# A change to a kernel

A Trainium2 kernel in raw Bass. Each change is traced through the code before it is run; then its result is given, and at the end why.

## The inputs

From the reference program:

~~~python
kernel_name = 'mk_conv_attn_hybrid_d4_conv_nchw256_r2_224a0c'
~~~

The reference program's inputs, by name, type and shape:

~~~text
x: float32 [4, 128, 32, 32]
L0_conv_theta_w: float32 [64, 128]
L0_conv_theta_b: float32 [64]
L0_conv_phi_w: float32 [64, 128]
L0_conv_phi_b: float32 [64]
L0_conv_g_w: float32 [64, 128]
L0_conv_g_b: float32 [64]
L0_conv_w_w: float32 [128, 64]
L0_conv_w_b: float32 [128]
L0_conv_gamma: float32 [128]
L0_conv_beta: float32 [128]
L1_conv_experts: float32 [8, 128, 128, 3, 3]
L1_conv_w_r1: float32 [128, 32]
L1_conv_b_r1: float32 [32]
L1_conv_w_r2: float32 [32, 8]
L1_conv_b_r2: float32 [8]
L1_conv_w_f1: float32 [16, 32]
L1_conv_b_f1: float32 [32]
L1_conv_w_f2: float32 [32, 1]
L1_conv_b_f2: float32 [1]
L2_attn_W_attn: float32 [128, 384]
L2_attn_W_proj: float32 [128, 128]
L2_ffn_attention_mask: float32 [8, 1, 1, 2048]
L2_ffn_wr: float32 [128, 1]
L2_ffn_br: float32 [1]
L2_ffn_w1: float32 [128, 512]
L2_ffn_b1: float32 [512]
L2_ffn_w2: float32 [512, 128]
L2_ffn_b2: float32 [128]
L3_attn_Wcq: float32 [128, 48]
L3_attn_q_norm_w: float32 [48]
L3_attn_Wq_nope: float32 [48, 512]
L3_attn_Wq_rope: float32 [48, 512]
L3_attn_Wckv: float32 [128, 32]
L3_attn_kv_norm_w: float32 [32]
L3_attn_Wk_nope: float32 [32, 512]
L3_attn_Wv: float32 [32, 512]
L3_attn_Wk_rope: float32 [128, 32]
L3_attn_W_imp: float32 [128, 1]
L3_attn_Wsel_k: float32 [128, 1024]
L3_attn_Wsel_v: float32 [128, 512]
L3_attn_Wwin_k: float32 [128, 1024]
L3_attn_Wwin_v: float32 [128, 512]
L3_attn_Wgate: float32 [128, 3]
L3_attn_Wproj: float32 [512, 128]
L3_ffn_gate_w: float32 [128, 8]
L3_ffn_gate_b: float32 [8]
L3_ffn_w1: float32 [8, 128, 512]
L3_ffn_b1: float32 [8, 512]
L3_ffn_w2: float32 [8, 512, 128]
L3_ffn_b2: float32 [8, 128]
~~~

## The kernel

This version passes the check below. Parts that the changes do not touch are left out, as marked.

~~~python
import itertools
import numpy as np
import concourse.bass as bass
from concourse import mybir
from contextlib import ExitStack
F32 = mybir.dt.float32
F32R = mybir.dt.float32r
BF16 = mybir.dt.bfloat16
U32 = mybir.dt.uint32
ALU = mybir.AluOpType
ACT = mybir.ActivationFunctionType
AX = mybir.AxisListType
B, C, HW, N = 4, 128, 32, 1024
NT = N // 128
TT = B * NT
HALF = 512
# ... lines 17 to 48 left out
CHUNKS = ((0, 4), (4, TAPS))
def stage_conv(nc, keep, P, T, ident, lohi, below, tri, identb, both, d):
    with ExitStack() as ctx:
# ... lines 52 to 123 left out
        jobs = [(b, n) for b in range(B) for n in range(len(CHUNKS))]
        with nc.Block() as block:
# ... lines 126 to 203 left out
            def _(pe):
# ... lines 205 to 297 left out
                def turn(b):
# ... lines 299 to 504 left out
HEADS_AT = 96
# ... lines 506 to 549 left out
class Course:
    def __init__(self):
# ... lines 552 to 554 left out
        self.tiles.sort(key=lambda t: (t[0], t[1]))
        self.first = [[t[0] for t in self.tiles].index(p) for p in pairs]
        self.final = [f + 2 * p + 1 for p, f in enumerate(self.first)]
        self.adds = []
        for p in pairs:
            f = self.first[p]
            for k in range(f + 1, self.final[p] + 1):
                q0, w = self.tiles[k][2:4]
# ... lines 563 to 574 left out
        jobs, uses = of("tx", "qk", "v", "far"), of("score", "turn")
# ... lines 576 to 580 left out
        self.bank = {st: n % 3 for n, st in enumerate(jobs)}
# ... lines 582 to 590 left out
def stage_attn2(nc, keep, PS, P, T, ident, identb, masks, turned, d, rows_in):
    with ExitStack() as ctx:
# ... lines 593 to 600 left out
        KS = [sb("KS%d" % x, [128, H2, N], F32R) for x in range(2)]
# ... lines 602 to 606 left out
        RT, RQ, RL = sb("RT", [128, PAIR2]), sb("RQ", [128, 2, PAIR2 // 32]), sb("RL", [128, 2, PAIR2])
# ... lines 608 to 614 left out
        ring = lambda st: P[course.bank[st]]
        turning = lambda st: P[course.turn_bank[st]]
        COPIES = 12 * 16
        def after(eng, *events):
            values = {}
            for name, st in filter(None, events):
                values[name] = max(count[name][st], values.get(name, 0))
            for name, value in values.items():
                eng.wait_ge(s[name], value)
# ... lines 624 to 631 left out
        with nc.Block() as block:
# ... lines 633 to 637 left out
                    after(sp, ("reduced", ("qk", b, w, 1)), b > 1 and ("scored", ("score", b - 2, len(tiles) - 1, 0)))
# ... lines 639 to 649 left out
            def _(pool):
                def add(b, n):
                    p, q0, w, one, other = course.adds[n]
                    total = KT[:, p % 2, :, q0:q0 + w]
                    first = n == 0 or course.adds[n - 1][0] != p
                    before = ("sum", b, p - 2) if p > 1 else ("sum", b - 1, p + 2) if b else None
# ... lines 656 to 670 left out
            def _(pe):
                def keep_clock():
                    for _ in range(40):
                        nc.tensor.matmul(P[7][:, 0:384], identb[:, :], masks.rearrange("p a n -> p (a n)"), start=True, stop=True)
# ... lines 675 to 693 left out
                def far_scores(st):
# ... lines 695 to 700 left out
                    bank, diagonal, rows = ring(st), c0 + w == (i + 1) * 128, slice(0, HEADS_AT)
# ... lines 702 to 708 left out
                def turn_maxima(st):
                    _, b, p = st
                    old = course.before_in_turn[st]
# ... lines 712 to 716 left out
                def key_major(st):
                    _, b, k, part = st
                    p, c, q0, w, masked = tiles[k]
                    old = course.before_in_turn[st]
                    after(pe, old and ("taken", old), k == course.first[p] and part == 0 and ("taken", ("turn", b, p)))
                    each, whole, rows = HALF // w, masked and w == 128, slice(0, HEADS_AT + H2)
# ... lines 723 to 732 left out
                def values(st):
                    _, b, k = st
                    p, c, q0, w, _ = tiles[k]
                    before = ("project", b, p - 2) if p > 1 else ("project", b - 1, p + 2) if b else None
# ... lines 737 to 788 left out
            def _(act):
# ... lines 790 to 797 left out
                def round_product(st):
# ... lines 799 to 802 left out
                    nc.scalar.activation(HI[:, w, half * HALF:(half + 1) * HALF], ring(st), ACT.Copy).then_inc(s["copied"], 1)
                def keep_values(st):
                    _, b, half = st
                    after(act, ("filled", st), b > 1 and ("weighed", ("value", b - 2, len(tiles) - 1)))
                    nc.scalar.activation(V[:, b % 2, 4 * half:4 * half + 4, :].rearrange("p t c -> p (t c)"), ring(st), ACT.Copy)\
                        .then_inc(s["copied"], 1)
# ... lines 809 to 814 left out
                def exponentials(st):
                    _, b, k, part = st
                    old = course.tile_before(b, k)
# ... lines 818 to 837 left out
            def _(dve):
# ... lines 839 to 864 left out
                def low_part(st):
# ... lines 866 to 868 left out
                    nc.vector.tensor_tensor(LO[:, w, cols], ring(st), HI[:, w, cols].bitcast(F32), ALU.subtract)\
                        .then_inc(s["reduced"], 1)
                def far_maxima(st):
# ... lines 872 to 877 left out
                    nc.vector.tensor_reduce(out, ring(st)[:, 0:heads * w].rearrange("p (h n) -> p h n", h=heads), AX.X, ALU.max,
                                            negate=True).then_inc(s["reduced"], 1)
# ... lines 880 to 883 left out
                def normalise(st):
                    _, b, p = st
                    x, bank = p % 2, P[6 + p % 2]
                    before = ("project", b, p - 2) if p > 1 else ("project", b - 1, p + 2) if b else None
                    after(dve, ("summed", ("sum", b, p)), ("weighed", ("value", b, course.final[p])))
                    nc.vector.transpose(RT[:, :], bank[:, PAIR2:]).then_inc(s["by_query"], 1)
                    after(dve, ("by_query", st))
                    nc.vector.reciprocal(RQ[:, x, :], RT[:, :].rearrange("p (b r) -> p b r", r=32)[:, :, 0]).then_inc(s["inverted"], 1)
                    after(dve, ("inverted", st))
                    nc.vector.transpose(RL[:, x, :].rearrange("p (b r) -> p b r", r=32),
                                        RQ[:, x, :, None].broadcast_to([128, PAIR2 // 32, 32])).then_inc(s["by_row"], 1)
                    after(dve, ("by_row", st), before and ("projected", before))
                    nc.vector.tensor_tensor(YT[:, x, :], bank[:, 0:PAIR2], RL[:, x, :], ALU.mult).then_inc(s["normal"], 1)
                def residual(st):
# ... lines 898 to 900 left out
                    nc.vector.tensor_tensor(t, t, P[6 + p % 2][:, 0:PAIR2], ALU.add).then_inc(s["residual"], 1)
# ... lines 902 to 923 left out
F = 4 * C
KEEP2 = N // 2 - 1
def rank_tiles(sb):
    return {"row": sb("rk_row", [128, N]), "col": sb("rk_col", [128, NT]), "cnt": sb("rk_cnt", [128, 2, NT]),
            "junk": sb("rk_junk", [128, NT, N], BF16), "same": sb("rk_same", [128, NT, 128], BF16), "rank": sb("rk_rank", [128, NT]),
            "least": sb("rk_least", [128, NT]), "one": sb("rk_one", [128, 1], BF16)}
# ... lines 930 to 933 left out
        last = nc.tensor.transpose(banks[t // 4][:, t % 4 * 128:(t % 4 + 1) * 128], rk["row"][:, t * 128:(t + 1) * 128], ident[:, :])
# ... lines 935 to 947 left out
def rank_vector(nc, dve, s, b, rk, below):
    row, col, cnt, junk = rk["row"], rk["col"], rk["cnt"], rk["junk"]
# ... lines 950 to 978 left out
def stage_ffn3(nc, keep, PS, P, T, ident, upto_tri, d, slots, out):
    with ExitStack() as ctx:
# ... lines 981 to 991 left out
        RX = sb("RX", [128, 7, TT])
# ... lines 993 to 1017 left out
        with nc.Block() as block:
# ... lines 1019 to 1152 left out
            def _(act):
                def keep_tokens(e):
                    act.wait_ge(s["xt3_ready"], e + 1)
                    nc.scalar.activation(XT[:, e % 2, 0:HALF], P[0], ACT.Copy)
                    nc.scalar.activation(XT[:, e % 2, HALF:], P[1][:, 0:CAP - HALF], ACT.Copy).then_inc(s["xt3_copied"], 1)
# ... lines 1158 to 1163 left out
                def keep_beside(b):
                    nc.scalar.activation(XA[:, of(b), C:2 * C], T[:, of(b), :], ACT.Copy).then_inc(s["beside"], 1)
                def keep_turned(b):
                    for h in range(2):
# ... lines 1168 to 1170 left out
                        nc.scalar.activation(XC[:, b % 2, h * HALF:(h + 1) * HALF], P[h], ACT.Copy).then_inc(s["xc_ready"], 1)
# ... lines 1172 to 1199 left out
            def _(dve):
# ... lines 1201 to 1228 left out
                def shift(b):
                    sl, row = of(b), lambda n: RX[:, n, of(b)]
# ... lines 1231 to 1236 left out
                def choose(b):
                    sl, wide = of(b), lambda a: a[:, :, None].broadcast_to([128, NT, E3])
                    row = lambda n: RX[:, n, of(b)]
# ... lines 1240 to 1251 left out
                def place(b):
                    sl, row = of(b), lambda n: RX[:, n, of(b)]
# ... lines 1254 to 1261 left out
                    nc.vector.tensor_tensor(SC[:, sl], row(6), tok[:, sl], ALU.add).then_inc(s["slot_ready"], 1)
# ... lines 1263 to 1321 left out
QUAD = 4
NQ = H3 // QUAD
DH = 64
VD = 32
QR_, KR_ = 48, 32
# ... lines 1327 to 1329 left out
CKW = KR_ + VD
LATENT = 3 * N + KEEP3 + 8
def stage_middle(nc, keep, P, T, ident, lohi, below, tri, latents, d, ahead):
    with ExitStack() as ctx:
# ... lines 1334 to 1341 left out
        w1, b1 = sf("w1", [C, F]), sf("b1", [128, 4])
        w2, b2 = sf("w2", [128, 4, C]), sf("b2", [128, C])
# ... lines 1344 to 1347 left out
        jobs = [(m, half) for half in range(2) for m in range(4)]
# ... lines 1349 to 1351 left out
        CF, XS, row = sb("CF", [CKW + QR_, N]), sb("XS", [C, KEEP3]), rk["row"]
# ... lines 1353 to 1370 left out
        shared, rows, hidden = P[0:2], P[2:4], P[4:6]
        outs = (P[6], P[5])
        kept, earlier, earlier2 = P[7][:, 0:KEEP3], P[7][:, 256:256 + NT], P[7][:, 272:272 + NT]
        means, counts, totals = P[7][:, 288:291], P[7][:, 304:304 + NT], P[7][:, 304 + NT:304 + 2 * NT]
        with nc.Block() as block:
# ... lines 1376 to 1419 left out
            def _(pe):
                def feed_rows(b):
# ... lines 1422 to 1426 left out
                    for h in range(2):
                        nc.tensor.matmul(rows[h], wrr[:, :], FXCs[b % 2][:, halves[h]], start=True, stop=True).then_inc(f["row_ready"], 1)
# ... lines 1429 to 1453 left out
                def project(b):
# ... lines 1455 to 1466 left out
                    for h in range(2):
                        nc.tensor.matmul(rows[h], wimpr[:, :], XC[:, halves[h]], start=True, stop=True).then_inc(s["row_ready"], 1)
# ... lines 1469 to 1545 left out
            def _(act):
                def feed_rows(b):
                    if b:
                        act.wait_ge(f["rk"], (b - 1) * RANK_STEPS + 2)
                    for h in range(2):
                        act.wait_ge(f["row_ready"], b * 2 + h + 1)
                        nc.scalar.activation(frk["row"][:, halves[h]], rows[h], ACT.Identity, bias=br[:, 0:1]).then_inc(f["row_copied"], 1)
# ... lines 1553 to 1557 left out
                def projected(b):
# ... lines 1559 to 1565 left out
                    for h in range(2):
                        act.wait_ge(s["row_ready"], b * 2 + h + 1)
                        nc.scalar.activation(row[:, halves[h]], rows[h], ACT.Copy).then_inc(s["row_copied"], 1)
                def latent_rows(b):
# ... lines 1570 to 1575 left out
                    for half in range(2):
                        act.wait_ge(s["lt_ready"], b * 2 + half + 1)
                        nc.scalar.activation(CF[:, halves[half]], shared[half][0:CKW + QR_, :], ACT.Copy).then_inc(s["lt_copied"], 1)
                    for half in range(2):
                        act.wait_ge(s["ckt_ready"], b * 2 + half + 1)
                        nc.scalar.activation(CKS[:, halves[half]], hidden[half], ACT.Copy).then_inc(s["ckt_round"], 1)
# ... lines 1582 to 1585 left out
                for i in range(B + 1):
# ... lines 1587 to 1600 left out
                    if i:
                        act.wait_ge(s["xs_ready"], i)
                        nc.scalar.activation(XS[:, :], kept, ACT.Copy).then_inc(s["xs_copied"], 1)
# ... lines 1604 to 1725 left out
ZS = 6
ROWS = 3 * QUAD
REACH = 64
# ... lines 1729 to 1731 left out
    def __init__(self, events, credit=0):
        ahead = [key for key, early in events if early]
        self.at = {key: n for n, (key, _) in enumerate(events)}
        self.early = {key: n for n, key in enumerate(ahead)}
        self.total, self.credit, self.base = len(events), credit, credit + len(ahead)
# ... lines 1737 to 1749 left out
        assert key not in self.early or self.at[key] >= self.last_owned, key
        value = self.base + self.at[key] + 1 - self.total
        assert value >= 1, key
        return value
def attention_tiles():
    halves, per, tiles = range(N // HALF), HALF // 128, []
    for p in halves:
        own = [(2, (per * p + i) * 128, i * 128, min(128 + REACH, HALF - i * 128), 0) for i in range(per)]
        tiles.append(own[0::2] + ([(2, (per * p - 1) * 128, 0, REACH, 1)] if p else []) + own[1::2])
        tiles.append([(1, 0, 0, HALF, None), (1, 128, 0, HALF, None)])
    for p in halves:
        tiles.append([(0, j * 128, 0, HALF, None) for j in range(per * p)] +
# ... lines 1762 to 1768 stand in the diff
score.4.3
# ... lines 1770 to 1777 stand in the diff
score.8.0 far.0.0 value.6.6 value.7.7 value.8.8 far.1.0 far.1.1
score.9.0 far.2.0 far.2.1 far.2.2 turn.1.0 far.2.3
score.9.1 far.3.0 far.3.1 ysum.1 far.3.2
# ... lines 1781 to 1784 left out
score.11.3 double.k0 far.4.4 far.5.0 +load.own far.5.1 value.9.9 value.10.10 value.11.11 add.8 far.5.2 far.5.3 add.9 add.10 add.11 add.12 add.13 add.14 add.15
score.12.0 far.5.4 turn.1.1 far.5.5 join.4 far.6.0
score.12.1 far.6.1
# ... lines 1788 to 1796 stand in the diff
score.14.3
score.15.0 +rope.s far.7.2 far.7.3 turn.1.2
score.15.1 far.7.4 far.7.5 far.7.6
score.16.0 far.7.7 +tr.s +a.w1 join.7 +rope.w0 turn.1.3 +tr.w0 value.14.14 +rot.w1 value.15.15 value.16.16 +split.tr.s add.17 add.18 add.19 add.20
score.17.0
score.17.1
score.17.2 +a.q0 +split.tr.w0 +rot.q0
score.17.3 +rope.w1
# ... lines 1805 to 1811 stand in the diff
score.19.3
score.20.0
score.20.1 +near.0.2 +near.0.3 ysum.4
score.20.2
score.20.3 +near.1.0 +near.1.1
# ... lines 1817 to 1819 left out
score.21.3 +near.1.2 +rope.w2 +tr.w2 +rope.q1 +double.w1 project.4 +double.s +tr.q1 +double.w0 +near.1.3 +split.tr.w2 +split.tr.q1 value.19.19 add.22 value.20.20 add.23 value.21.21
score.22.0
score.22.1
score.22.2
score.22.3 +near.2.0 +near.2.1
# ... lines 1825 to 1831 stand in the diff
+score.2.0
+score.2.1
+score.3.0 +rope.w3 +v.vw.1 +rope.q2 ysum.5 +v.vs.0 +tr.w3 +split.tr.w3 +a.q3 +rot.q3 +double.w3 project.5 +value.0.0 +value.1.1 +value.2.2 +add.0 +add.1 +value.3.3 +add.2 +add.3 +add.4 +add.5 +add.6 +sum.0 +rope.q3 +norm.0
"""
class Plan:
    def __init__(self):
        by_z = attention_tiles()
        self.tiles = [(z, *t) for z, ts in enumerate(by_z) for t in ts]
        self.half = [z // 2 if z < 4 else z - 4 for z in range(ZS)]
        self.first = [sum(map(len, by_z[:z])) for z in range(ZS)]
        self.final = [f + len(ts) - 1 for f, ts in zip(self.first, by_z)]
        self.count = count = len(self.tiles)
        self.place, at = [], 0
# ... lines 1845 to 1854 left out
        for z in range(ZS):
            held = [None] * (HALF // REACH)
            for k in range(self.first[z], self.final[z] + 1):
                q0, w = self.tiles[k][3:5]
# ... lines 1859 to 1881 left out
    def needs(self, k):
        def of(k):
            z, x, c, q0, w, _ = self.tiles[k]
# ... lines 1885 to 1888 left out
        return of(k) - set().union(*(of(other) for other in range(self.first[z - (x == 1)], k)))
    def arrange(self):
        place = lambda arg: int(arg) if arg.isdigit() else arg
# ... lines 1892 to 1899 stand in the diff
            return [(key, early) for _, key, early in rows]
# ... lines 1901 to 1915 stand in the diff
        self.rotated = events("rope", "rot")
        events("rope_added", "rope")
        events("wk_round", "wk")
        events("wk_split", "wk")
        for name, parts in (("next", 7), ("own", 5)):
# ... lines 1921 to 1926 left out
        self.bank = {key: n % 3 for n, (key, _) in enumerate(self.jobs)}
        self.turn_bank = {key: 3 + n % 3 for n, (key, _) in enumerate(self.uses)}
        self.slot = {g: n % 2 for n, g in enumerate(st[2] for st in self.steps if st[1] == "a")}
    def value(self, name, key, q, at):
        places, count, times = self.sem[name]
        value = count.now(key, q) if places[key] <= at else count.past(key, q)
# ... lines 1933 to 1935 left out
    def all_of(self, name, passes):
        _, count, times = self.sem[name]
# ... lines 1938 to 1942 left out
    def before(events, key, q, same):
        names = [name for name, early in events if not Plan.left_out(q, early)]
        n = names.index(key)
        passed = [name for name, _ in events] if q is not None else names[:n + 1]
        return next((name for name in names[n - 1::-1] if n and same(name)),
                    next((name for name in passed[:passed.index(key):-1] if same(name)), None))
def first_loads(ahead, d, entry, g):
    XC, XS, WQ, WKW, WKS, WVW, WVS, _ = ahead
# ... lines 1951 to 1955 left out
def stage_heads(nc, keep, PS, P, T, ident, identb, masks, turned, latents, d, slots, emptied, ahead):
    with ExitStack() as ctx:
        def sb(name, shape, dt=F32):
            return ctx.enter_context(nc.sbuf_tensor("a3_" + name, shape, dt))
        QH, QL = sb("QH", [128, QUAD, N], F32R), sb("QL", [128, QUAD, N], F32R)
# ... lines 1961 to 1964 left out
        KS, KW = by_head[:, :, 0:KEEP3], by_head[:, :, KEEP3:]
        KSB = KSW[:, QUAD * SPAN:].rearrange("p (h n) -> p h n", h=QUAD)
        KWB = sb("KWB", [128, QUAD, N], F32R)
# ... lines 1968 to 1972 left out
        RT, RQ = sb("RT", [128, HALF]), sb("RQ", [128, HALF // 32])
# ... lines 1974 to 1976 left out
        CF = sb("CF", [CKW + QR_, N])
# ... lines 1978 to 1988 left out
        plan = Plan()
        steps, tiles = plan.steps, plan.tiles
        s = {n: keep.enter_context(nc.semaphore("a3_" + n)) for n in (*plan.sem, "ready", "projection", "rows")}
        keys, upper, vals = (K1, KS, KW), (K1B, KSB, KWB), (V1, VS, VW)
        ring = lambda key: P[plan.bank[key]]
        turning = lambda key: P[plan.turn_bank[key]]
        last_part = lambda k: ("score", k, plan.parts(k) - 1)
        tokens = lambda g: slice(2 * int(g[1:] or 0) * 128, (2 * int(g[1:] or 0) + 2) * 128)
        odd_even = lambda t, e, rows, cols: t[rows, e:QUAD:2, cols]
        consumer = {"a": "rope", "v": "copied", "tr": "reduced", "k1": "reduced", "near": "reduced", "far": "reduced"}
        def after(eng, q, at, *events):
            values = {}
            for name, key in filter(None, events):
                value = plan.value(name, key, q, at)
                if value is not None:
                    values[name] = max(value, values.get(name, 0))
            for name, value in values.items():
                eng.wait_ge(s[name], value if q is None else q * plan.a_pass(name) + value)
        def exp_of(k, q0=None, w=None):
# ... lines 2008 to 2020 left out
        with nc.Block() as block:
            @block.sync
            def _(sp):
                def load(name, g, b, q, at):
                    entry = latents[bass.ds(b, 1), :, :].rearrange("b p n -> (b p) n")
                    if name == "next":
                        if q is not None:
                            after(sp, q, at, ("filled", plan.jobs[-1][0]))
                            sp.wait_ge(s["ready"], 6)
                            for dst, src in first_loads(ahead, d, entry, g):
                                sp.dma_start(dst, src).then_inc(s["ld_next"], 16)
                    else:
                        after(sp, q, at, ("copied", ("v", "v1", 1)), ("copied", ("k1", 3)))
                        sp.wait_ge(s["ready"], 6)
                        for dst, src in ((CF[:, :], entry[0:CKW + QR_, N:2 * N]),
# ... lines 2036 to 2039 left out
                            sp.dma_start(dst, src).then_inc(s["ld_own"], 16)
                def double(name, q, at):
                    if name[0] == "k":
                        half = int(name[1])
                        after(sp, q, at, ("copied", ("k1", 2 * half + 1)))
                        cols, low, high = slice(half * HALF, half * HALF + HALF), K1, K1B
                    else:
                        after(sp, q, at, ("copied", ("tr", name)))
                        c = 256 * int(name[1]) if name[0] == "w" else 0
                        cols, low, high = slice(c, c + 256), {"w": KW, "s": KS}[name[0]], {"w": KWB, "s": KSB}[name[0]]
# ... lines 2050 to 2070 left out
            def _(pool):
                def rope(g, q, at):
# ... lines 2073 to 2075 left out
                    for c in (0, VD // 2):
                        other = VD // 2 - c
                        last = nc.gpsimd.tensor_tensor(TM[:, x, :, 32 + c:48 + c], r[:, :, 0, c:c + 16],
                                                       r[:, :, 1, other:other + 16], ALU.add)
                    last.then_inc(s["rope_added"], 1)
                def add(n, q, at):
                    z, k, q0, w, one, other = plan.adds[n]
# ... lines 2083 to 2086 left out
                    after(pool, q, at, ("taken", last_part(k)), first and ("scored", ("sum", (z - 2) % ZS)),
                          one is None and ("added", ("add", n - 1)))
                    one_in = total if one is None else exp_of(one, q0, w)
                    other_in = zero[:, 0:1, None].broadcast_to([128, QUAD, w]) if other is None else exp_of(other, q0, w)
# ... lines 2091 to 2097 stand in the diff
                        after(pool, q, at, ("y_added", ("ysum", 2 * p + 1)), ("proj_ready", ("project", 9 - z)))
                        nc.gpsimd.tensor_tensor(YT[:, :], YA[:, p, :], YB[:, :], ALU.add).then_inc(s["y_added"], 1)
                def one_pass(q):
                    for at, (ahead, what, *args) in enumerate(steps):
# ... lines 2102 to 2111 left out
                for x in (2, 1, 0):
                    pool.dma_start(upper[x][DH:DH + ROWS, :, :], d["branch_rows"][:, x, :, 0:upper[x].shape[2]]).then_inc(s["rows"], 16)
                one_pass(None)
                with nc.Fori(0, FINAL, engines=[pool.engine], hint_back_edge=True) as q:
                    one_pass(q)
                one_pass(FINAL)
            @block.tensor
            def _(pe):
# ... lines 2120 to 2131 stand in the diff
                        last = nc.tensor.matmul(ring(key)[:, j * 256:(j + 1) * 256], src[:, c:c + 128], w[:, :],
                                                start=True, stop=True)
# ... lines 2134 to 2140 stand in the diff
                            last = nc.tensor.transpose(ring(key)[:, c:c + 128], TM[:, plan.slot[g], j * QUAD + h:j * QUAD + h + 2, :]
                                                       .rearrange("p h c -> p (h c)"), ident[:, :])
# ... lines 2143 to 2156 stand in the diff
                        last = nc.tensor.matmul(ring(key)[:, t * 128:(t + 1) * 128], src[:, c:c + 128], w[:, :],
                                                start=True, stop=True)
                    last.then_inc(s["filled"], 1)
                def near_scores(key, q, at):
# ... lines 2161 to 2170 stand in the diff
                                                start=m == 0, stop=x == 1 and m == 1)
                    if x == 2:
                        add = masks[:, 1:3, :].rearrange("p a n -> p (a n)")[:, 256 - w:]
                        last = nc.tensor.matmul(bank[:, 0:2 * w].rearrange("p (m w) -> p m w", m=2), identb[:, :],
                                                add[:, None, :].broadcast_to([128, 2, w]), start=False, stop=True)
                    last.then_inc(s["filled"], 1)
                def far_scores(key, q, at):
# ... lines 2178 to 2184 stand in the diff
                                                K1[:, h0 + m, c0:c0 + w], start=m == 0, stop=not diagonal and m == heads - 1)
                    if diagonal:
                        ends = bank[:, 0:heads * w].rearrange("p (m w) -> p m w", m=heads)[:, :, w - 128:w]
                        last = nc.tensor.matmul(ends, identb[:, :], masks[:, 0, None, :].broadcast_to([128, heads, 128]),
                                                start=False, stop=True)
                    last.then_inc(s["filled"], 1)
                def turn_maxima(key, q, at):
                    _, x, p = key
                    i = 2 * p + 1
                    made = ("reduced", ("near", i, QUAD - 1)) if x == 0 else ("joined", ("join", i)) if i > 3 else \
# ... lines 2195 to 2200 left out
                def key_major(key, q, at):
                    _, k, part = key
                    z, x, c, q0, w, mask = tiles[k]
                    p = plan.half[z]
                    made = []
# ... lines 2206 to 2223 left out
                                                start=False, stop=True)
                    last.then_inc(s["scored"], 1)
                def values(k0, k1, q, at):
                    z, x = tiles[k0][0:2]
# ... lines 2228 to 2234 stand in the diff
                    for k in range(k0, k1 + 1):
                        _, _, c, q0, w, _ = tiles[k]
                        if by_product(z, q):
                            for h in range(QUAD):
                                nc.tensor.matmul(P[0][h * VD:(h + 1) * VD, q0:q0 + w], ones[:, :], exp_of(k)[:, h, :],
# ... lines 2240 to 2244 left out
                        last.then_inc(s["weighed"], 1)
# ... lines 2246 to 2261 left out
                def keep_clock(count, bank=P[7]):
                    for _ in range(count):
                        nc.tensor.matmul(bank[:, 0:384], identb[:, :], masks.rearrange("p a n -> p (a n)"), start=True, stop=True)
                def one_pass(g, q):
                    for at, (ahead, *key) in enumerate(steps):
# ... lines 2267 to 2285 left out
                        elif what == "score":
                            if q is None and key == ("score", 0, 0):
                                pe.wait_ge(s["rows"], 48)
# ... lines 2289 to 2303 left out
            def _(act):
                def copy_group(key, q, at):
                    g = key[1]
                    old = plan.before([e for e in plan.jobs if e[0][0] == "a"], key, q, lambda o: plan.slot[o[1]] == plan.slot[g])
                    after(act, q, at, ("filled", key), old and ("filled", ("tr", old[1])))
                    nc.scalar.activation(TM[:, plan.slot[g], :, 0:DH - VD], ring(key).rearrange("p (a c) -> p a c", c=DH)[:, :, 0:DH - VD],
                                         ACT.Copy).then_inc(s["copied"], 1)
                def round_turned(key, q, at):
                    g = key[1]
                    after(act, q, at, ("filled", key))
                    for rows in (slice(0, DH), slice(DH, 128))[:2 if g[0] == "q" else 1]:
                        for e in range(2):
# ... lines 2316 to 2321 stand in the diff
                    after(act, q, at, ("filled", key))
                    for e in range(2):
                        last = nc.scalar.activation(K1[0:DH, 2 * u + e, half * HALF:(half + 1) * HALF], ring(key)[e * DH:(e + 1) * DH, :],
                                                    ACT.Copy)
                    last.then_inc(s["copied"], 1)
                def keep_values(key, q, at):
                    _, kind, x = key
                    dst, nt, gate = {"v1": (V1, 4, 0), "vs": (VS, 2, 1), "vw": (VW, 4, 2)}[kind]
                    after(act, q, at, ("ld_own", ("load", "own")), ("filled", key))
                    nc.scalar.activation(dst[:, 4 * x:4 * x + nt, :].rearrange("p t c -> p (t c)"), ring(key)[:, 0:nt * 128],
                                         ACT.Identity, scale=gates[:, gate:gate + 1]).then_inc(s["copied"], 1)
                def round_weights(q, at):
                    after(act, q, at, ("ld_own", ("load", "own")))
                    nc.scalar.activation(WKH[:, :, :], WK1[:, :, :], ACT.Copy).then_inc(s["wk_round"], 1)
# ... lines 2336 to 2377 left out
            def _(dve):
                def rotate(g, q, at):
                    x, c = plan.slot[g], 2 * int(g[1:] or 0)
                    v = ring(("a", g)).rearrange("p (a h c) -> p a h c", a=2, h=QUAD)[:, :, :, 32:]
                    both = [128, 2, QUAD, 2, VD]
                    old = plan.before(plan.rotated, ("rot", g), q, lambda other: plan.slot[other[1]] == x)
                    after(dve, q, at, ("copied", ("a", g)), old and ("rope_added", ("rope", old[1])))
# ... lines 2385 to 2391 stand in the diff
                            half, u = divmod(key[1], QUAD // 2)
                            cols, h = slice(half * HALF, (half + 1) * HALF), 2 * u + e
                            high, low = K1[0:DH, h, cols], K1[DH:, h, cols]
                        else:
                            g, bank = key[1], bank.rearrange("p (u c) -> p u c", u=2)
                            keys_of = {"q": QH, "w": KW, "s": KS}[g[0]]
                            high = odd_even(keys_of, e, slice(0, DH), tokens(g))
# ... lines 2399 to 2405 left out
                    last.then_inc(s["reduced"], 1)
                def split_weights(q, at):
                    after(dve, q, at, ("wk_round", ("wk",)))
                    nc.vector.tensor_tensor(WKL[0:CKW, :, :], WK1[0:CKW, :, :], WKH[0:CKW, :, :].bitcast(F32),
                                            ALU.subtract).then_inc(s["wk_split"], 1)
                def near_maxima(key, q, at):
# ... lines 2412 to 2415 left out
                    nc.vector.tensor_reduce(NM[:, i, DH:].rearrange("p (h x) -> p h x", x=3)[:, h:h + 2, x],
                                            ring(key)[:, 0:2 * w].rearrange("p (h n) -> p h n", h=2), AX.X, ALU.max,
                                            negate=True).then_inc(s["reduced"], 1)
                def far_maxima(key, q, at):
# ... lines 2420 to 2424 left out
                    else:
                        out = NM[:, i, DH:].rearrange("p (h x) -> p h x", x=3)[:, h0:h0 + heads, 0]
                    nc.vector.tensor_reduce(out, ring(key)[:, 0:heads * w].rearrange("p (h n) -> p h n", h=heads), AX.X, ALU.max,
                                            negate=True).then_inc(s["reduced"], 1)
                def join_maxima(i, q, at):
                    after(dve, q, at, ("reduced", ("far", i, len(plan.chunks[i]) - 1)))
# ... lines 2431 to 2449 stand in the diff
                def residual(z, b, q, at):
                    p, per = plan.half[z], HALF // 128
                    after(dve, q, at, ("proj_ready", ("project", z)))
                    t = T[:, bass.ds(b * NT + per * p, per), :].rearrange("p a c -> p (a c)")
                    nc.vector.tensor_tensor(t, t, P[6 + z % 2], ALU.add).then_inc(s["residual"], 1)
                def one_pass(b, q):
                    for at, (ahead, *key) in enumerate(steps):
# ... lines 2457 to 2465 left out
                        elif what == "near":
                            near_maxima(key, q, at)
                        elif what == "far":
                            far_maxima(key, q, at)
                        elif what == "join":
# ... lines 2471 to 2476 stand in the diff
                nc.vector.memset(WV[:, :], 0.0).then_inc(s["ready"], 1)
                nc.vector.memset(MX[:, 1, 1, 3:4], 0.0).then_inc(s["ld_next"], 16 * 7)
                nc.vector.memset(NM[:, :, :].bitcast(F32), 0.0).then_inc(s["ready"], 1)
                for n, name in enumerate(name for name in plan.sem if plan.sem[name][1].credit):
                    nc.vector.memset(MX[:, n // 8, n // 4 % 2, n % 4:n % 4 + 1], 0.0).then_inc(s[name], plan.sem[name][1].credit)
# ... lines 2482 to 2491 left out
        PS = ctx.enter_context(nc.psum_tensor("PS", [128, 8, HALF], F32))
        P = [PS[:, i, :] for i in range(8)]
# ... lines 2494 to 2496 left out
        identb, both = sb("identb", [128, 128], BF16), sb("masks", [128, 7, 128], BF16)
# ... lines 2498 to 2518 left out
def host_arrays(i):
# ... lines 2520 to 2542 left out
    nope, rope = a["L3_attn_Wq_nope"].reshape(48, H3, 32), a["L3_attn_Wq_rope"].reshape(48, H3, 32)
# ... lines 2544 to 2602 left out
~~~

## The check

Each version is built for the chip and then run in the instruction-level simulator with its race detector on. The run must end, and the outputs must be finite and agree with the reference within bounds. A version can fail by a data race, a semaphore race, a deadlock, NaN or inf, wrong values, a read of memory that it has not written, or a refusal by the build. The simulator fills memory that was never written with NaN and refuses most reads of bytes that still belong to an earlier tile. The race detector takes semaphore waits and drains, with what follows from them, as order. Queue order serves between TensorE's matmuls and transposes, except in the row-tile case below; on another engine it does not order a compute instruction's write after an earlier compute instruction's read, whatever the distance. It also counts as data races, when nothing orders them, two engines on one PSUM bank and 32-partition quadrant, reads included; two matmuls from different row tiles of one tiling mode into one bank and quadrant; and two Pool instructions in which different Q7 cores both read or both write the same 16 partitions, the cores being counted from each operand's start partition. A wait on an engine's compute instruction covers its earlier compute instructions. Most reads of SBUF or PSUM bytes last written under another tensor's name are refused, padding included.

## Change 1, to the kernel above

~~~diff
--- before.py
+++ after.py
@@ -1762,7 +1762,7 @@
                      [(0, (per * p + i) * 128, i * 128, HALF - i * 128, 2) for i in range(per)])
     return tiles
 ORDER = """
-wk tr.q2 tr.q3 split.tr.q2 split.tr.q3
+tr.q2 tr.q3 split.tr.q2 split.tr.q3
 score.4.0
 score.4.1 v.v1.0 near.4.0
 score.4.2
@@ -1770,8 +1770,8 @@
 score.5.0 +load.next near.4.1 near.4.2 near.4.3
 score.5.1 near.5.0
 score.5.2
-score.5.3 near.5.1 near.5.2 v.v1.1 near.5.3 near.6.0 value.4.4 near.6.1 near.6.2 near.6.3 turn.0.2 near.7.0 value.5.5 add.7 near.7.1 near.7.2 k1.0 near.7.3
-score.6.0 split.k1.0 k1.1 sum.1 norm.1 turn.0.3 k1.2 split.k1.1 split.k1.2
+score.5.3 near.5.1 near.5.2 v.v1.1 wk near.5.3 near.6.0 value.4.4 near.6.1 near.6.2 near.6.3 turn.0.2 near.7.0 value.5.5 add.7 near.7.1 near.7.2 k1.0 near.7.3 scale.0
+score.6.0 split.k1.0 k1.1 sum.1 norm.1 scale.1 turn.0.3 k1.2 split.k1.1 split.k1.2
 score.6.1 k1.3 split.k1.3
 score.7.0
 score.7.1
@@ -1788,9 +1788,9 @@
 score.12.2
 score.12.3 far.6.2 far.6.3
 score.13.0
-score.13.1 far.6.4 far.6.5 join.5 sum.2 norm.2 +a.s
+score.13.1 far.6.4 far.6.5 join.5 sum.2 norm.2 scale.2 +a.s
 score.13.2
-score.13.3 +rot.s far.6.6 far.6.7 value.12.12 add.16 sum.3 norm.3 value.13.13 +a.w0 +rot.w0 join.6 far.7.0
+score.13.3 +rot.s far.6.6 far.6.7 value.12.12 add.16 sum.3 norm.3 scale.3 value.13.13 +a.w0 +rot.w0 join.6 far.7.0
 score.14.0 far.7.1
 score.14.1
 score.14.2
@@ -1805,7 +1805,7 @@
 score.18.0 ysum.3
 score.18.1 +tr.w1
 score.18.2
-score.18.3 +v.vw.0 +rope.q0 +tr.q0 sum.4 +split.tr.w1 norm.4 value.17.17 value.18.18 add.21 +split.tr.q0 +a.w2 +rot.w2 +a.q1
+score.18.3 +v.vw.0 +rope.q0 +tr.q0 sum.4 +split.tr.w1 norm.4 scale.4 value.17.17 value.18.18 add.21 +split.tr.q0 +a.w2 +rot.w2 +a.q1
 score.19.0
 score.19.1 double.k1
 score.19.2 +rot.q1 +near.0.0 +near.0.1
@@ -1825,7 +1825,7 @@
 score.23.0 +near.2.2 +near.2.3
 score.23.1 +double.w2 +near.3.0 add.24 +near.3.1 +turn.0.0
 score.24.0 +near.3.2 +near.3.3 +a.w3 +a.q2 +rot.q2
-+score.0.0 +turn.0.1 value.22.22 add.25 value.23.23 value.24.24 add.26 +rot.w3 add.27 sum.5 norm.5
++score.0.0 +turn.0.1 value.22.22 add.25 value.23.23 value.24.24 add.26 +rot.w3 add.27 sum.5 norm.5 scale.5
 +score.0.1
 +score.1.0
 +score.1.1
@@ -1892,8 +1892,9 @@
         return [(word[0] == "+", *map(place, word.lstrip("+").split("."))) for word in ORDER.split()]
     def count_events(self):
         found = {}
-        def events(name, *whats, times=1, credit=0):
+        def events(name, *whats, times=1, credit=0, only=None):
             rows = [(at, tuple(st[1:]), st[0]) for at, st in enumerate(self.steps) if st[1] in whats]
+            rows = [row for row in rows if only is None or only(row[1])]
             if name == "weighed":
                 rows = [(at, ("value", k), early) for at, key, early in rows for k in range(key[1], key[2] + 1)]
             found[name] = ({key: at for at, key, _ in rows}, Count([(key, early) for _, key, early in rows], credit), times)
@@ -1901,15 +1902,16 @@
         self.jobs = events("filled", "a", "tr", "k1", "v", "near", "far")
         events("copied", "a", "tr", "k1", "v")
         events("reduced", "near", "far", "split")
+        events("upper", "tr", only=lambda key: key[1][0] == "q")
         events("joined", "join")
         self.uses = events("scored", "score", "turn", "sum", credit=16)
         events("taken", "score", "turn")
         events("weighed", "value", credit=8)
         events("added", "add", credit=8)
         events("by_query", "norm", credit=8)
-        events("inverted", "norm")
-        events("by_row", "norm")
-        events("normal", "norm", credit=12)
+        events("inverted", "scale")
+        events("by_row", "scale")
+        events("normal", "scale", credit=12)
         events("y_added", "ysum", credit=8)
         events("proj_ready", "project", credit=4)
         events("residual", "project", credit=4)
@@ -2091,7 +2093,7 @@
                     nc.gpsimd.tensor_tensor(total, one_in, other_in, ALU.add).then_inc(s["added"], 1)
                 def branch_sum(z, q, at):
                     p = plan.half[z]
-                    after(pool, q, at, ("normal", ("norm", z)))
+                    after(pool, q, at, ("normal", ("scale", z)))
                     if z < 4:
                         nc.gpsimd.tensor_tensor(YA[:, p, :], YA[:, p, :], YB[:, :], ALU.add).then_inc(s["y_added"], 1)
                     else:
@@ -2120,12 +2122,15 @@
                 def bank_free(key, q):
                     old = plan.before(plan.jobs, key, q, lambda other: plan.bank[other] == plan.bank[key])
                     return old and (consumer[old[0]], ("split", *old) if old[0] in ("tr", "k1") else ("rot", old[1]) if old[0] == "a" else old)
+                def bank_read(key, q):
+                    old = plan.before(plan.jobs, key, q, lambda other: plan.bank[other] == plan.bank[key])
+                    return old and old[0] == "tr" and old[1][0] == "q" and ("copied", old)
                 def turn_free(key, q):
                     old = plan.before(plan.uses, key, q, lambda other: plan.turn_bank[other] == plan.turn_bank[key])
                     return old and (("by_query", ("norm", old[1])) if old[0] == "sum" else ("taken", old))
                 def group(key, q, at):
                     g = key[1]
-                    after(pe, q, at, ("ld_next", ("load", "next")), g[0] == "q" and ("ld_own", ("load", "own")), bank_free(key, q))
+                    after(pe, q, at, ("ld_next", ("load", "next")), g[0] == "q" and ("ld_own", ("load", "own")), bank_free(key, q), bank_read(key, q))
                     src, w = {"q": (CF, WQ), "w": (XC, WKW), "s": (XS, WKS)}[g[0]]
                     for j in range(2):
                         c = (2 * int(g[1:] or 0) + j) * 128
@@ -2134,7 +2139,7 @@
                     last.then_inc(s["filled"], 1)
                 def turn_group(key, q, at):
                     g = key[1]
-                    after(pe, q, at, ("rope_added", ("rope", g)), bank_free(key, q))
+                    after(pe, q, at, ("rope_added", ("rope", g)), bank_free(key, q), bank_read(key, q))
                     for h in range(0, QUAD, 2):
                         for j in range(2):
                             c = (h + j) * 128
@@ -2143,14 +2148,14 @@
                     last.then_inc(s["filled"], 1)
                 def key_product(key, q, at):
                     half, u = divmod(key[1], QUAD // 2)
-                    after(pe, q, at, key[1] == 0 and ("wk_split", ("wk",)), bank_free(key, q))
+                    after(pe, q, at, key[1] == 0 and ("wk_split", ("wk",)), bank_free(key, q), bank_read(key, q))
                     cols, heads = slice(half * HALF, (half + 1) * HALF), slice(2 * u, 2 * u + 2)
                     nc.tensor.matmul(ring(key), WKH[:, heads, :].rearrange("p h c -> p (h c)"), CKS[:, cols], start=True, stop=False)
                     nc.tensor.matmul(ring(key), WKL[:, heads, :].rearrange("p h c -> p (h c)"), CKS[:, cols],
                                      start=False, stop=True).then_inc(s["filled"], 1)
                 def value_product(key, q, at):
                     _, kind, x = key
-                    after(pe, q, at, ("ld_own", ("load", "own")) if kind == "v1" else ("ld_next", ("load", "next")), bank_free(key, q))
+                    after(pe, q, at, ("ld_own", ("load", "own")) if kind == "v1" else ("ld_next", ("load", "next")), bank_free(key, q), bank_read(key, q))
                     src, w, nt = {"v1": (CF, WV, 4), "vw": (XC, WVW, 4), "vs": (XS, WVS, 2)}[kind]
                     for t in range(nt):
                         c = (4 * x + t) * 128
@@ -2161,10 +2166,9 @@
                     _, i, n = key
                     made = {0: ("s", "w0", "q0"), 2: ("w1", "q1"), 4: ("q2",), 6: ("q3",)}[i] if n == 0 and i % 2 == 0 else ()
                     bank, x, w, c0 = ring(key), *near_part(i, n)
-                    after(pe, q, at, bank_free(key, q))
-                    if i == 4 and n == 0:
-                        keep_clock(9, bank)
-                    after(pe, q, at, *(("reduced", ("split", "tr", g)) for g in made))
+                    after(pe, q, at, bank_free(key, q), bank_read(key, q))
+                    after(pe, q, at, *(("reduced", ("split", "tr", g)) for g in made),
+                          *(("copied", ("tr", g)) for g in made if g[0] == "q"))
                     for m in range(2):
                         h = 2 * (n % 2) + m
                         last = nc.tensor.matmul(bank[:, m * w:(m + 1) * w], QH[:, h, i * 128:(i + 1) * 128], keys[x][:, h, c0:c0 + w],
@@ -2178,7 +2182,7 @@
                     _, i, n = key
                     h0, heads, c0, w = chunk(i, n)
                     made = [("reduced", ("split", "k1", 1 if i == 0 else 3))] if n == 0 and i in (0, 4) else []
-                    after(pe, q, at, bank_free(key, q), *made)
+                    after(pe, q, at, bank_free(key, q), bank_read(key, q), *made)
                     bank, diagonal = ring(key), c0 + w == (i + 1) * 128
                     for m in range(heads):
                         last = nc.tensor.matmul(bank[:, m * w:(m + 1) * w], QH[:, h0 + m, i * 128:(i + 1) * 128],
@@ -2228,7 +2232,7 @@
                     made = []
                     if k0 == plan.first[z]:
                         made = [("copied", {0: ("v", "v1", 1), 1: ("v", "vs", 0), 2: ("v", "vw", 1)}[x]),
-                                ("residual", ("project", z + 4)) if z < 2 else ("normal", ("norm", z - 2))]
+                                ("residual", ("project", z + 4)) if z < 2 else ("normal", ("scale", z - 2))]
                     if by_product(z, q) and k0 == plan.first[z]:
                         made.append(("reduced", ("far", NT - 1, len(plan.chunks[NT - 1]) - 1)))
                     after(pe, q, at, ("taken", last_part(k1)), *made)
@@ -2316,6 +2320,8 @@
                             last = nc.scalar.activation(odd_even({"q": QH, "w": KW, "s": KS}[g[0]], e, rows, tokens(g)),
                                                         ring(key)[e * DH:(e + 1) * DH, :].rearrange("p (u c) -> p u c", u=2),
                                                         ACT.Copy, scale=0.125 if g[0] == "q" else 1.0)
+                        if g[0] == "q" and rows.start == 0:
+                            last.then_inc(s["upper"], 1)
                     last.then_inc(s["copied"], 1)
                 def round_product(key, q, at):
                     half, u = divmod(key[1], QUAD // 2)
@@ -2385,7 +2391,7 @@
                     nc.vector.tensor_tensor(R[:, x, :, :, :, :], v[:, :, :, None, :].broadcast_to(both),
                                             angles[:, c:c + 2, None, :, :].broadcast_to(both), ALU.mult).then_inc(s["rope"], 1)
                 def split(key, q, at):
-                    after(dve, q, at, ("copied", key))
+                    after(dve, q, at, ("upper" if key[0] == "tr" and key[1][0] == "q" else "copied", key))
                     for e in range(2):
                         bank = ring(key)[e * DH:(e + 1) * DH, :]
                         if key[0] == "k1":
@@ -2431,19 +2437,20 @@
                     nc.vector.tensor_reduce(NM[:, i, DH:].rearrange("p (h x) -> p h x", x=3)[:, :, 0],
                                             MX[:, i % 2, :, :].rearrange("p a h -> p h a"), AX.X, ALU.min).then_inc(s["joined"], 1)
                 def normalise(z, q, at):
-                    p, bank = plan.half[z], P[6 + z % 2]
                     sums, summed = turning(("sum", z)), ("scored", ("sum", z))
                     if by_product(z, q):
                         sums, summed = P[0], ("weighed", ("value", plan.final[z]))
+                    after(dve, q, at, summed, ("normal", ("scale", (z - 1) % ZS)))
+                    nc.vector.transpose(RT[:, :], sums).then_inc(s["by_query"], 1)
+                def weigh_sums(z, q, at):
+                    p, bank = plan.half[z], P[6 + z % 2]
                     own = z < 4 and z % 2 == 0
-                    after(dve, q, at, summed, ("normal", ("norm", (z - 1) % ZS)))
-                    nc.vector.transpose(RT[:, :], sums).then_inc(s["by_query"], 1)
                     after(dve, q, at, ("by_query", ("norm", z)))
                     nc.vector.reciprocal(RQ[:, :], RT[:, :].rearrange("p (b r) -> p b r", r=32)[:, :, 0]).then_inc(s["inverted"], 1)
-                    after(dve, q, at, ("inverted", ("norm", z)))
+                    after(dve, q, at, ("inverted", ("scale", z)))
                     nc.vector.transpose(RT[:, :].rearrange("p (b r) -> p b r", r=32),
                                         RQ[:, :, None].broadcast_to([128, HALF // 32, 32])).then_inc(s["by_row"], 1)
-                    after(dve, q, at, ("by_row", ("norm", z)), ("weighed", ("value", plan.final[z])),
+                    after(dve, q, at, ("by_row", ("scale", z)), ("weighed", ("value", plan.final[z])),
                           not own and ("y_added", ("ysum", {1: 5, 3: 1, 4: 3, 5: 4}[z])))
                     nc.vector.tensor_tensor(YA[:, p, :] if own else YB[:, :], bank[:, :], RT[:, :], ALU.mult)\
                         .then_inc(s["normal"], 1)
@@ -2471,6 +2478,8 @@
                             join_maxima(key[1], q, at)
                         elif what == "norm":
                             normalise(key[1], q, at)
+                        elif what == "scale":
+                            weigh_sums(key[1], q, at)
                         elif what == "project":
                             residual(key[1], b, q, at)
                 nc.vector.memset(WKL[:, :, :].bitcast(F32), 0.0).then_inc(s["ready"], 1)
~~~

### Trace

1. Hunks in order.
- ORDER: `wk` moves from the first line to after `v.v1.1`; `scale.0` is added after `near.7.3`, and `scale.1` to `scale.5` directly after `norm.1` to `norm.5`.
- `events` gains the filter `only`.
- New semaphore `upper` over `tr` steps of q groups; `inverted`, `by_row`, `normal` are now keyed by `scale`.
- `branch_sum` waits on `("normal", ("scale", z))`.
- New `bank_read` waits on `copied` of the bank's previous user if that was a q `tr`; it is added to `group`, `turn_group`, `key_product`, `value_product`, `near_scores`, `far_scores`.
- `near_scores` drops `keep_clock(9, bank)` and also waits on `copied` of q groups in `made`.
- `values` waits on `normal` of `("scale", z - 2)`.
- `round_turned` adds `then_inc(s["upper"], 1)` after the first row half of a q group.
- `split` waits on `upper` instead of `copied` for q `tr` keys.
- `normalise` keeps the first transpose into `RT`; `weigh_sums` takes the rest; the DVE dispatch gains `scale`.

2. ScalarE accesses in `round_turned` for a q group. The loops are `for rows in (slice(0, DH), slice(DH, 128))` and `for e in range(2)`, and the source is `ring(key)[e * DH:(e + 1) * DH, :]`, which does not depend on `rows`. With DH = 64 the four activations are:
- A1: rows 0:64, e=0, reads bank partitions 0 to 63.
- A2: rows 0:64, e=1, reads partitions 64 to 127, increments `upper`.
- A3: rows 64:128, e=0, reads partitions 0 to 63.
- A4: rows 64:128, e=1, reads partitions 64 to 127, increments `copied`.
`upper` and `copied` sit on different instructions, so no instruction carries two increments.

3. VectorE accesses in `split`. It now begins with `after(dve, q, at, ("upper" ..., key))`, then runs `for e in range(2): bank = ring(key)[e * DH:(e + 1) * DH, :]`. For a `tr` key it sets `bank.rearrange("p (u c) -> p u c", u=2)` and `high = odd_even(keys_of, e, slice(0, DH), tokens(g))`. The instruction itself, lines 2399 to 2405, is left out. The printed lines show that `split` reads the bank: it slices it per `e`, and `bank_free` names `("split", *old)` on `reduced` as the consumer of a `tr` bank. The SBUF input `high` is QH rows 0:64, written by A1 and A2, and the wait on A2 covers both.

4. Does anything separate the PSUM reads of `split` from A3 and A4? Before the change the wait was on `copied`, which A4 increments, so all four ScalarE reads were over first. Now the only printed wait is on `upper`. Take the first ORDER line, `tr.q2 tr.q3 split.tr.q2 split.tr.q3`. VectorE waits for `upper` of `tr.q2`, which A2 posts. It then reads `ring(("tr","q2"))` partitions 0 to 63 for e=0. ScalarE goes straight on to A3, which reads the same bank, partitions 0 to 63, quadrants 0 and 1. A3 and A4 wait on nothing from VectorE, and VectorE waits on nothing after A2. For e=1, the VectorE read of partitions 64 to 127 stands unordered against A4 in the same way. The Trainium skill, page "PSUM — Partial Sum Buffer", states that two engines on one bank and quadrant collide, a ScalarE read with a VectorE read included, even on disjoint columns. The check counts that pair as a data race. The pair is unordered on every schedule, since no semaphore links them.

5. Could another VectorE wait cover A4? For `split.tr.q2`, a covering wait would have to rest on A4 of `tr.q2` or on a ScalarE instruction after it, directly or through another engine that waited for one. The VectorE step before it in the loop is the previous pass's `+norm.0`, waiting on `scored` and `normal`, both of which precede `tr.q2` on TensorE or VectorE, so neither that A4 nor anything later is implied. For `split.tr.q3`, the wait on `upper` of `tr.q3` covers A4 of `tr.q2` but not A3 and A4 of `tr.q3`. `+tr.q0` and `+tr.q1` come still earlier, in `one_pass(None)`: `+tr.q0 sum.4 +split.tr.w1 norm.4 scale.4 ... +split.tr.q0`. There `split.tr.w1` waits on `copied` of `tr.w1`, issued before `tr.q0`. Whether the unmarked steps run in that first pass is decided in left-out lines. The finding for q2 and q3 does not depend on them.

6. SBUF side of the same pair. A3 and A4 write QH rows 64:128; `high` is rows 0:64, so those do not overlap. The destination of the low part for q groups is in the left-out lines and is not judged.

7. `bank_read` and `near_scores`. Since `reduced` of `split` no longer implies A4, TensorE needs its own wait before refilling the bank. `bank_read` gives `("copied", old)` in all six job kinds, so TensorE writes follow A4. `near_scores` reads QH over 128 rows and now waits on `copied` of q0 to q3 at i = 0, 2, 4, 6. `after` filters `False` and `None` through `filter(None, events)`. These waits close the TensorE side only; none is on VectorE. The removed `keep_clock(9, bank)` carried no wait or increment, and the first score matmul has `start=m == 0`.

8. `RT` between `norm.0` and `scale.0`. `+norm.0` ends a pass and writes `RT`; `scale.0` reads it in the next pass after `near.7.3`, waiting on `by_query`. `norm.1` overwrites `RT` only after `("normal", ("scale", 0))`, and `scale.0` stands before `norm.1` in ORDER. `norm.0` waits on `scale.5`, placed earlier. Whether other VectorE code uses `RT` is not shown. `values` for z=2 waits on `scale.0`; `value.7.7` or its neighbours come after it in ORDER, so no cycle appears. `normal` still has six increments a pass and credit 12, but `scale.0` is no longer early. The effect on `now` and `past` lies in left-out lines of `Count`.

9. `wk`. It now follows `v.v1.1` and precedes `k1.0`, which waits on `wk_split`. `round_weights` waits on `ld_own`. It overwrites WKH long after the previous pass's `k1.3`, and ScalarE's `round_product` waited on `filled` of that job, so the write is ordered. One more semaphore, `upper`, is allocated; the total cannot be formed from the printed lines.

10. Weighing. The certain fault is step 4: VectorE's `split` and ScalarE's second pair of copies read the same PSUM bank and quadrants with no order between them, for every q group. A count error in `normal` or a refusal over the extra semaphore is only possible and is not shown by any printed line. The forecast is a data race, a PSUM bank conflict at the first `split.tr` of a q group.

Verdict before the run: it fails with a data race (chance of passing: 4 in 100).

### Result

The version failed with a data race.

~~~text
PsumBankConflict: PSUM bank conflict (core 0): DVE READ(PS) and the earlier Activation READ(PS) both use PSUM bank 1, partitions 0-31, and nothing orders them: the earlier instruction is Activation instruction #379 and engine DVE is only synchronized with Activation instructions through #378.
Prior Instruction I-9415 : ACT Activation out=[dt.float32r@a3_QH_set+262144:[[4096, 64], [2048, 2], [1, 256]]] in=[dt.float32@PS_set+512:[[4096, 64], [1, 512]], 0, 0.125, 0] func=ActivationFunctionType.Copy 
Current Instruction I-10280 : DVE TensorScalarPtr wait:S[a3_upper]>=1 out=[dt.float32r@a3_QL_set:[[4096, 64], [2048, 2], [1, 256]]] in=[dt.float32@PS_set+512:[[4096, 64], [1, 512]], 0.125, dt.float32@a3_QH_set:[[4096, 64], [2048, 2], [1, 256]]] op0=AluOpType.mult reverse0=False op1=AluOpType.subtract reverse1=False apply_transpose=False is_tensor_scalar_addr=False is_scalar_tensor_tensor=True is_tensor_tensor_scan=False negate_second_output=False 
~~~

## Trying a fix

Step 4 found this fault. Activation #379 (I-9415) is A3, still reading PSUM bank 1; DVE I-10280 waits only for `a3_upper` at 1, posted by A2, #378. ScalarE needs a second source that is not PSUM: finished QH rows 0:64, after its own `upper` wait.

~~~diff
--- before.py
+++ after.py
@@ -2319,8 +2319,10 @@
                         for e in range(2):
                             last = nc.scalar.activation(odd_even({"q": QH, "w": KW, "s": KS}[g[0]], e, rows, tokens(g)),
-                                                        ring(key)[e * DH:(e + 1) * DH, :].rearrange("p (u c) -> p u c", u=2),
-                                                        ACT.Copy, scale=0.125 if g[0] == "q" else 1.0)
+                                                        ring(key)[e * DH:(e + 1) * DH, :].rearrange("p (u c) -> p u c", u=2)
+                                                        if rows.start == 0 else odd_even(QH, e, slice(0, DH), tokens(g)).bitcast(F32),
+                                                        ACT.Copy, scale=0.125 if g[0] == "q" and rows.start == 0 else 1.0)
                         if g[0] == "q" and rows.start == 0:
                             last.then_inc(s["upper"], 1)
+                            after(act, q, at, ("upper", key))
                     last.then_inc(s["copied"], 1)
                 def round_product(key, q, at):
~~~

A3 and A4 leave PSUM, so `upper` covers every ScalarE read of the bank, and the early `split` stays. The value is already scaled and rounded, hence scale 1.0. A later A1 is ordered after these QH reads through TensorE's `copied` wait and `filled`. Risks: the left-out count code for the new `upper` wait, and a second fault in `scale.0` or `wk` hidden so far. Chance of passing: 79 in 100.

The patched version passed the check.

The run confirms that the patch cures the fault: the second pair of copies reads SBUF, and `split` keeps its early start on `upper`. The patched version was not run on a chip. It adds one ScalarE wait on its own semaphore. The waits on `copied` in `bank_read` now ask for more than the bank needs. The moves of `wk` and `scale` passed with the rest, but no run tested them alone.

## Why change 1 failed

The check counts two engines on one PSUM bank and 32-partition quadrant as a race when nothing orders them, reads included. The Trainium skill, page "PSUM — Partial Sum Buffer", states that such a pair raises `PSUM_COLLISION` when the accesses overlap and that the readers then mostly get wrong data, so on a chip this version could end with an error and wrong values (not run). Before the change, `split` waited on `copied`, posted by the last of the four activations.

The trace in hindsight. Step 4 decided it, on step 2's list of four activations. Step 3 inferred the PSUM read from `bank_free`, the instruction being left out; the message confirms it. Step 5 left open whether the first pass meets the fault: `a3_upper>=1` and column 0 of both QH and QL point to `tr.q0`, since `tokens` starts q2 at column 512. Step 6's open destination is `a3_QL_set`, rows from 0. The patched version keeps `upper`, the `scale` steps and the moved `wk`, so the count error and the refusal over an extra semaphore that steps 8 to 10 held possible did not appear.

To carry over. When a consumer's wait moves to an earlier instruction of another engine, list the PSUM bank and quadrants that the producer's later instructions still touch. Two engines reading one bank and quadrant need an order even though neither writes.
